# A change to a kernel

A Trainium2 kernel in raw Bass. Each change is traced through the code before it is run; then its result is given, and at the end why.

## The inputs

From the reference program:

~~~python
kernel_name = 'mk_gnn_ffn_d1_gnn_r32_57d9bd'
~~~

The reference program's inputs, by name, type and shape:

~~~text
x: float32 [3125, 256]
src: int32 [53125]
dst: int32 [53125]
edge_type_16: int32 [53125]
edge_weight1: float32 [53125, 1]
L0_gnn_weight: float32 [16, 256, 256]
L0_ffn_Wr: float32 [256, 8]
L0_ffn_br: float32 [8]
L0_ffn_W1: float32 [8, 256, 512]
L0_ffn_b1: float32 [8, 512]
L0_ffn_W2: float32 [8, 512, 256]
L0_ffn_b2: float32 [8, 256]
L0_ffn_gamma: float32 [256]
L0_ffn_beta: float32 [256]
~~~

## The kernel

This version passes the check below. Parts that the changes do not touch are left out, as marked.

~~~python
import numpy as np
import concourse.bass as bass
from concourse import mybir
from contextlib import ExitStack
F32 = mybir.dt.float32
F32R = mybir.dt.float32r
I32 = mybir.dt.int32
U32 = mybir.dt.uint32
ALU = mybir.AluOpType
ACT = mybir.ActivationFunctionType
AX = mybir.AxisListType
P = 128
N_NODES, D = 3125, 256
N_RELS = 16
N_EDGES = 53125
N_EXPERTS, D_FF, TOP_K = 8, 512, 2
LN_EPS = 1e-5
CAPACITY = float(-(-N_NODES * 5 // (4 * N_EXPERTS)))
KH = D // P
NT = -(-N_NODES // P)
LAST = N_NODES - (NT - 1) * P
CHUNK = 512
NCH = -(-N_EDGES // CHUNK)
CT = CHUNK // P
TAIL = N_EDGES - (NCH - 1) * CHUNK
NO_NODE = 1 << 19
N_TILES = NCH * CT
GT = 3
NGR = -(-N_TILES // GT)
WINS = (11, 15, 17)
PLACE = (0, 5, 11)
WK = max(WINS) * N_RELS
GN = PLACE[-1] + WINS[-1]
GN_LAST = PLACE[1] + WINS[1]
RN = 3 * P
RW = RN + GN
FRONT = 32
PACE = N_NODES * GT * P / N_EDGES
def drift(g):
    return min(GN, 10 + 2 * min(g, NGR - 1 - g))
def first_node(g):
    return PACE * g - drift(g)
def last_node(g):
    return min(PACE * g + drift(g) + GN - 1, N_NODES - 1 + GN)
GROUPS_FOR = [min([g for g in range(1, NGR) if first_node(g) >= P * (t + 1)] + [NGR]) for t in range(NT)]
TILES_BEFORE = [max(0, int(last_node(g) - RN) // P + 1) if last_node(g) >= RN else 0 for g in range(NGR)]
CROSSES = [int(PACE * g + drift(g) + GN) // RN > int(max(0, first_node(g))) // RN for g in range(NGR)]
UNITS = N_RELS * KH
PER_GROUP = 6
def plan():
    at, out = 0, []
    for g in range(NGR):
        start = at
        while at < NT * UNITS and at - start < PER_GROUP and GROUPS_FOR[at // UNITS] < g:
            at += 1
        out.append((start, at))
    out.append((at, NT * UNITS))
    return out
PLAN = plan()
DONE_AT = [next(g for g in range(NGR + 1) if PLAN[g][1] >= (t + 1) * UNITS) for t in range(NT)]
assert all(TILES_BEFORE[g] == 0 or DONE_AT[TILES_BEFORE[g] - 1] <= g for g in range(NGR))
XBLOCKS = ((0, 3), (3, 8), (8, 14), (14, 19), (19, 23), (23, NT))
TG = 2 * P
NG = -(-NT * P // TG)
NF = D_FF // P
NQ = TOP_K * NF
NU = NQ // 2
ACOLS = NG * TG
KEYS = P * N_RELS
NEWTON = 11
assert NT % 2 == 1 and NG == 13
def gnn_ffn(nc, x_in, src_in, dst_in, rel_in, norm_in, w_in, wr_in, br_in, w1_in, b1_in, w2_in, b2_in,
            gamma_in, beta_in, out):
    xn_d = nc.dram_tensor("xn_d", [NT * P, D], F32, kind="Internal").ap()
    xn_tiles = xn_d.rearrange("(t p) d -> p t d", p=P)
    ctx = ExitStack()
    with ctx:
        base = [16512]
        def region(nbytes):
            at = base[0]
            base[0] = at + -(-nbytes // 32) * 32
            assert base[0] <= nc.sbuf_usable_end, base[0]
            return at
        def at(name, shape, dtype, offset):
            return nc.alloc_sbuf_tensor_at(name, shape, dtype, offset=offset)
        def sb(name, shape, dtype=F32):
            return at(name, shape, dtype, region(4 * int(np.prod(shape[1:]))))
        def sem(name):
            return ctx.enter_context(nc.semaphore(name))
        x = sb("x", [P, NT, D])
        acc = sb("acc", [P, KH, ACOLS])
        r_xl = region(4 * 2 * NG * D)
        xl = at("xl", [P, 2 * NG, D], F32, r_xl)
        w0 = at("w0", [P, NGR], F32, r_xl)
        b1_rows = at("b1_rows", [N_EXPERTS * NF, P], F32, r_xl + 576)
        fl = at("fl", [P, 2, N_TILES], F32, r_xl + 1088)
        fl_row = at("fl_row", [1, 8, NGR + 1], F32, r_xl + 4416)
        ident = sb("ident", [P, P])
        ones = sb("ones", [P, P])
        minus_half = sb("minus_half", [P, 6])
# ... lines 101 to 136 left out
        iota = sb("iota", [P, WK])
        place0 = sb("place0", [1, NGR], I32)
        place1 = sb("place1", [1, NGR], I32)
        flag = sb("flag", [1, 2], I32)
        fl_col = sb("fl_col", [P, 2])
        norm_flat = norm_col[:].rearrange("p c j -> p (c j)")
        idx_flat = idx_col[:].rearrange("p c j -> p (c j)")
        key_flat = key_col[:].rearrange("p c j -> p (c j)")
# ... lines 145 to 149 left out
        xn = at("xn", [P, NT, D], F32, r_agg)
# ... lines 151 to 164 left out
        agg = ring[:, FRONT:FRONT + KH * N_RELS * RW].rearrange("p (h r n) -> p h r n", h=KH, r=N_RELS)
# ... lines 166 to 195 left out
        ps = ctx.enter_context(nc.psum_tensor("ps", [P, 8, 512], F32))
        bank = [ps[:, i, :] for i in range(8)]
        win_flat = bank[7][:, 0:N_TILES]
        x_in_sem = [sem(f"x_in{b}") for b in range(len(XBLOCKS))]
        src_here, dst_here, rel_here, norm_here = sem("src_here"), sem("dst_here"), sem("rel_here"), sem("norm_here")
        consts_in, bc_in, w_here = sem("consts_in"), sem("bc_in"), sem("w_here")
        x_zeroed, rows_filled, ident_ready = sem("x_zeroed"), sem("rows_filled"), sem("ident_ready")
        pool_step, consts_ready = sem("pool_step"), sem("consts_ready")
        stat1_ready, mv1_ready, rstd1_ready, nb1_ready, xn_ready = (
            sem("stat1_ready"), sem("mv1_ready"), sem("rstd1_ready"), sem("nb1_ready"), sem("xn_ready"))
        xn_stored = sem("xn_stored")
        floats_ready, meta_tp, idx_ready_sem, meta_copied, dve_meta = (
            sem("floats_ready"), sem("meta_tp"), sem("idx_copied"), sem("meta_copied"), sem("dve_meta"))
        dst_ready, w0_ps, flag_cols, flag_ps, places_ready, keys_ready, flag_ready = (
            sem("dst_ready"), sem("w0_ps"), sem("flag_cols"), sem("flag_ps"), sem("places_ready"),
            sem("keys_ready"), sem("flag_ready"))
        gathered = [sem(f"gathered{k}") for k in range(4 * GT)]
        hi_ready, lo_ready, sel_ready = sem("hi_ready"), sem("lo_ready"), sem("sel_ready")
# ... lines 214 to 218 left out
        xl_ready, xl_tp, xlt_ready = sem("xl_ready"), sem("xl_tp"), sem("xlt_ready")
# ... lines 220 to 222 left out
        fb_evac, fb_transformed, fb_x, fb_ln, fb_xl, fb_tp, fb_xlt, fb_keys, fb_kept, fb_closed = (
            sem("fb_evac"), sem("fb_transformed"), sem("fb_x"), sem("fb_ln"), sem("fb_xl"), sem("fb_tp"),
            sem("fb_xlt"), sem("fb_keys"), sem("fb_kept"), sem("fb_closed"))
# ... lines 226 to 232 left out
        b1_tp, b1t_ready, b1s_ready = sem("b1_tp"), sem("b1t_ready"), sem("b1s_ready")
# ... lines 234 to 239 left out
        rstd3_ready, zg_ready, xb_ready, o_ready = (
            sem("rstd3_ready"), sem("zg_ready"), sem("xb_ready"), sem("o_ready"))
        out_written = [sem("out_written0"), sem("out_written1")]
        HALVES = (slice(0, D_FF // 2), slice(D_FF // 2, D_FF))
        full = LAST // 16 * 16
        def tiles_of(g):
            return range(GT * g, min(GT * g + GT, N_TILES))
        def sums(g):
            return ps[:, 2 * (g % 2):2 * (g % 2) + 2, :]
        def rows_of(t):
            return LAST if t == NT - 1 else P
        block = ctx.enter_context(nc.Block())
        def nop_waits(engine):
            engine.nop(nofuse=True)
        def flat(a):
            return a.rearrange("(c e) -> c e", e=CHUNK)
        @block.sync
        def _(sp):
            for b, (t0, t1) in enumerate(XBLOCKS):
                end = min(t1, NT - 1)
                sp.dma_start(x[:, t0:end, :], x_in[t0 * P:end * P, :].rearrange("(t p) d -> p t d", p=P)
                             ).then_inc(x_in_sem[b], 16)
            sp.wait_ge(x_zeroed, 1)
            sp.dma_start(x[0:full, NT - 1, :], x_in[(NT - 1) * P:(NT - 1) * P + full, :]).then_inc(x_in_sem[-1], 16)
            sp.dma_start(x[full:LAST, NT - 1, :], x_in[(NT - 1) * P + full:N_NODES, :]).then_inc(x_in_sem[-1], 16)
            for b, (t0, t1) in enumerate(XBLOCKS):
                sp.wait_ge(xn_ready, t1)
                sp.dma_start(xn_tiles[:, t0:t1, :], xn[:, t0:t1, :]).then_inc(xn_stored, 16)
            for r in range(N_RELS):
                sp.dma_start(w[:, r, :, :], w_in[r].rearrange("(h p) o -> p h o", p=P)).then_inc(w_here, 16)
            sp.dma_start(b1_rows[:], b1_in.rearrange("e (j p) -> (e j) p", p=P)).then_inc(consts_in, 16)
            sp.dma_start(wr[:], wr_in.rearrange("(h p) e -> p h e", p=P)).then_inc(consts_in, 16)
            sp.dma_start(br[:], br_in.unsqueeze(0)).then_inc(consts_in, 16)
            sp.dma_start(gamma[:], gamma_in.unsqueeze(0).to_broadcast([P, D])).then_inc(bc_in, 16)
            sp.dma_start(beta[:], beta_in.unsqueeze(0).to_broadcast([P, D])).then_inc(bc_in, 16)
            sp.wait_ge(summed, NGR)
            for e in range(N_EXPERTS):
                sp.dma_start(w1_all[:, e, :, :], w1_in[e].rearrange("(h p) f -> p h f", p=P)).then_inc(w1_in_sem, 16)
            sp.wait_ge(flag_ready, 1)
            general = sp.value_load(flag[0:1, 0:1], min_val=0, max_val=1)
            with sp.If(general):
                sp.wait_ge(xl_ready, NT)
                sp.dma_start(x[:, 0:NT - 1, :], x_in[0:(NT - 1) * P, :].rearrange("(t p) d -> p t d", p=P)
                             ).then_inc(fb_x, 16)
                sp.dma_start(x[0:LAST, NT - 1, :], x_in[(NT - 1) * P:N_NODES, :]).then_inc(fb_x, 16)
            sp.wait_ge(idx_ready, 1)
            for k in range(TOP_K):
                e = sp.value_load(top_i[0:1, k:k + 1], min_val=0, max_val=N_EXPERTS - 1)
                sp.dma_start(w2_raw[:, k * NF:(k + 1) * NF, :], w2_in.rearrange("e (j p) d -> e p j d", p=P)[e]
                             ).then_inc(w2_got[k], 16)
                sp.dma_start(b2_pair[0:1, k, :], b2_in[bass.ds(e, 1), :]).then_inc(b2_got, 16)
            def store_out(gi, b, full_group):
                sp.wait_ge(o_ready, gi + 1)
                if full_group:
                    sp.dma_start(out[bass.ds(gi * TG, TG), :].rearrange("(s p) d -> p s d", p=P),
                                 o[:, b, :, :]).then_inc(out_written[b], 16)
                else:
                    sp.dma_start(out[gi * TG:gi * TG + full, :], o[0:full, b, 0, :]).then_inc(out_written[b], 16)
                    sp.dma_start(out[gi * TG + full:N_NODES, :], o[full:LAST, b, 0, :]).then_inc(out_written[b], 16)
            with sp.Fori(0, NG // 2 - 1) as i:
                for b in range(2):
                    store_out(2 * i + b, b, True)
            store_out(NG - 3, 0, True)
            store_out(NG - 2, 1, True)
            store_out(NG - 1, 0, False)
            sp.wait_ge(out_written[0], 16 * (NG // 2) + 32)
            sp.wait_ge(out_written[1], 16 * (NG // 2))
        @block.gpsimd
        def _(pool):
            steps = [0]
            def after(ins):
                steps[0] += 1
                ins.then_inc(pool_step, 1)
                pool.wait_ge(pool_step, steps[0])
            cut = NCH // 32 * 32
            nc.gpsimd.memset(src_rows[cut:NCH, :], 0).then_inc(rows_filled, 1)
            nc.gpsimd.memset(dst_rows[cut:NCH, :], NO_NODE).then_inc(rows_filled, 1)
            nc.gpsimd.memset(rel_rows[cut:NCH, :], 0).then_inc(rows_filled, 1)
            nc.gpsimd.memset(norm_rows[cut:NCH, :], 0.0).then_inc(rows_filled, 1)
            pool.wait_ge(rows_filled, 4)
            nc.gpsimd.memset(x[:, NT - 1, :], 0.0).then_inc(x_zeroed, 1)
            nc.gpsimd.memset(eps[:], LN_EPS)
            nc.gpsimd.memset(minus_half[:], -0.5)
            after(nc.gpsimd.memset(ident[:], 0.0))
# ... lines 324 to 326 left out
            after(nc.gpsimd.iota(iota_i[:], [[1, WK]], base=0, channel_multiplier=0))
            nc.gpsimd.tensor_copy(iota[:], iota_i[:]).then_inc(consts_ready, 1)
            for b, (t0, t1) in enumerate(XBLOCKS):
                pool.wait_ge(mv1_ready, t1)
                after(nc.gpsimd.tensor_tensor(ve1[:, t0:t1], mv1[:, t0:t1, 1], eps[:, 0:t1 - t0], ALU.add))
                nc.gpsimd.tensor_tensor(rstd1[:, t0:t1], ve1[:, t0:t1], minus_half[:, 0:t1 - t0], ALU.pow
                                        ).then_inc(rstd1_ready, 1)
            nc.gpsimd.memset(acc[:, :, NT * P:ACOLS], 0.0)
            pool.wait_ge(xn_stored, 16 * len(XBLOCKS))
            pool.wait_ge(idx_ready_sem, 1)
            for gr in range(NGR):
                if gr >= 4:
                    pool.wait_ge(lo_ready, GT * (gr - 4) + GT)
                nop_waits(pool)
                for j in tiles_of(gr):
                    slot = j % (4 * GT)
# ... lines 343 to 345 left out
                    ).then_inc(gathered[slot], 16)
            pool.wait_ge(flag_ready, 1)
            general = pool.value_load(flag[0:1, 0:1], min_val=0, max_val=1)
            with pool.If(general):
                pool.wait_ge(transformed, NT)
                pool.wait_ge(xl_ready, NT)
                nc.gpsimd.memset(fb_zero[:], 0.0)
                nc.gpsimd.iota(fb_int[:], [[1, KEYS]], base=0, channel_multiplier=0).then_inc(fb_const, 1)
                pool.wait_ge(fb_const, 1)
                nc.gpsimd.tensor_copy(fb_iota[:], fb_int[:]).then_inc(fb_const, 1)
                with pool.Fori(0, NT) as t:
                    with pool.Fori(0, NCH) as c:
# ... lines 358 to 370 left out
            def rstd_pool(var, out_ap, n, half, ready, step_at, count=1):
                nc.gpsimd.tensor_tensor(var_eps[:, 0:n], var, eps[:, 0:n], ALU.add).then_inc(pool_step, 1)
                pool.wait_ge(pool_step, step_at)
                nc.gpsimd.tensor_tensor(out_ap, var_eps[:, 0:n], half, ALU.pow).then_inc(ready, count)
            def add_b2(gi, n):
                cols = xl[:, bass.ds(gi * 2, n), :]
                nc.gpsimd.tensor_tensor(cols, cols, b2c[:].unsqueeze(1).to_broadcast([P, n, D]), ALU.add
                                        ).then_inc(xlb_ready, 1)
            def rstd_out(gi, b, n, step_at):
                pool.wait_ge(mv3_ready, gi + 1)
                rstd_pool(mv3[:, b, 0:n, 1], rstd3[:, bass.ds(gi * 2, n)], n, minus_half[:, 0:n],
                          rstd3_ready, step_at)
            def add_beta(gi, n):
                cols = x[:, bass.ds(gi * 2, n), :]
                nc.gpsimd.tensor_tensor(cols, cols, beta[:].unsqueeze(1).to_broadcast([P, n, D]), ALU.add
                                        ).then_inc(xb_ready, 1)
# ... lines 387 to 424 left out
            def load_rows(rows, src, here):
                nc.scalar.dma_start(rows[0:cut, :], flat(src[0:cut * CHUNK])).then_inc(here, 16)
                nc.scalar.dma_start(rows[cut:end, :], flat(src[cut * CHUNK:end * CHUNK])).then_inc(here, 16)
                nc.scalar.dma_start(rows[end:NCH, 0:TAIL], src[end * CHUNK:N_EDGES].unsqueeze(0)).then_inc(here, 16)
# ... lines 429 to 434 left out
            def tile_cols(b):
                return bank[b][:, 0:CT * NCH].rearrange("p (j c) -> p c j", j=CT)
# ... lines 437 to 578 left out
        def _(dve):
# ... lines 580 to 582 left out
            V = nc.vector
            meta = [0]
            def after(ins):
                meta[0] += 1
                ins.then_inc(dve_meta, 1)
                dve.wait_ge(dve_meta, meta[0])
            def tile_cols(b):
                return bank[b][:, 0:CT * NCH].rearrange("p (j c) -> p c j", j=CT)
            def stats(b):
                t0, t1 = XBLOCKS[b]
                dve.wait_ge(x_in_sem[b], 48 if t1 == NT else 16)
                for t in range(t0, t1):
                    V.bn_stats(stat1[:, t, :], x[:, t, :]).then_inc(stat1_ready, 1)
                dve.wait_ge(stat1_ready, t1)
                nop_waits(dve)
                for t in range(t0, t1):
                    V.bn_aggr(mv1[:, t, :], stat1[:, t, :]).then_inc(mv1_ready, 1)
# ... lines 600 to 633 left out
            for i in range(GT):
                n = len(range(i, N_TILES, GT))
                V.scalar_tensor_tensor(out=win_flat[:, i:N_TILES:GT], in0=key_flat[:, i:N_TILES:GT],
                                       scalar=float(-N_RELS * PLACE[i]), in1=w0[:, 0:n], op0=ALU.add,
                                       op1=ALU.subtract).then_inc(keys_ready, 1)
            dve.wait_ge(keys_ready, GT)
            def places():
                p0, wraps, pl = fl_row[:, 0, 0:NGR], fl_row[:, 1, 0:NGR], fl_row[:, 2, 0:NGR]
                after(V.tensor_scalar(p0, w0[0:1, :], 1.0 / N_RELS, float(N_NODES - 1), ALU.mult, ALU.min))
                after(V.tensor_scalar(wraps, p0, float(RN), None, ALU.is_ge))
                for m in range(2, -(-N_NODES // RN)):
                    after(V.scalar_tensor_tensor(out=wraps, in0=p0, scalar=float(RN * m), in1=wraps, op0=ALU.is_ge,
                                                 op1=ALU.add))
                after(V.scalar_tensor_tensor(out=pl, in0=wraps, scalar=float(-RN), in1=p0, op0=ALU.mult, op1=ALU.add))
                V.tensor_copy(place0[:], pl).then_inc(dve_meta, 1)
                V.tensor_scalar(place1[:], pl, float(FRONT - RN), float(FRONT - GN), ALU.add, ALU.max).then_inc(dve_meta, 1)
                meta[0] += 2
                dve.wait_ge(dve_meta, meta[0])
                dve.sem_inc(places_ready, 1)
            def misses():
                a, b = fl[:, 0, :], fl[:, 1, :]
                after(V.tensor_scalar(a, key_flat, float(N_RELS * N_NODES), None, ALU.is_lt))
                for i in range(GT):
                    V.scalar_tensor_tensor(out=a[:, i:N_TILES:GT], in0=win_flat[:, i:N_TILES:GT],
                                           scalar=float(N_RELS * WINS[i]), in1=a[:, i:N_TILES:GT], op0=ALU.is_ge,
                                           op1=ALU.mult).then_inc(dve_meta, 1)
                meta[0] += GT
                dve.wait_ge(dve_meta, meta[0])
                after(V.scalar_tensor_tensor(out=a, in0=win_flat, scalar=0.0, in1=a, op0=ALU.is_lt, op1=ALU.max))
                n = GT * (NGR - 1)
                for i in range(GT):
                    V.scalar_tensor_tensor(out=b[:, i:n:GT], in0=key_flat[:, i:n:GT], scalar=float(-N_RELS),
                                           in1=w0[:, 1:NGR], op0=ALU.add, op1=ALU.is_ge).then_inc(dve_meta, 1)
                meta[0] += GT
                dve.wait_ge(dve_meta, meta[0])
                after(V.tensor_tensor(a[:, 0:n], a[:, 0:n], b[:, 0:n], ALU.max))
                V.tensor_reduce(fl_col[:, 0:1], a, AX.X, ALU.max).then_inc(flag_cols, 1)
                row = lambda k, n=NGR: fl_row[:, k, 0:n]
                first = w0[0:1, :]
                after(V.tensor_scalar(row(3), iota[0:1, 0:NGR], -N_RELS * PACE, None, ALU.mult))
                after(V.tensor_tensor(row(3), row(3), first, ALU.add))
                after(V.scalar_tensor_tensor(out=row(3), in0=row(3), scalar=-1.0, in1=row(3), op0=ALU.mult, op1=ALU.max))
                after(V.tensor_scalar(row(4), iota[0:1, 0:NGR], 2.0 * N_RELS, 10.0 * N_RELS, ALU.mult, ALU.add))
                after(V.tensor_scalar(row(5), iota[0:1, 0:NGR], -2.0 * N_RELS, (10.0 + 2 * (NGR - 1)) * N_RELS,
                                      ALU.mult, ALU.add))
                after(V.scalar_tensor_tensor(out=row(4), in0=row(4), scalar=float(GN * N_RELS), in1=row(5), op0=ALU.min,
                                             op1=ALU.min))
                after(V.tensor_tensor(row(4), row(3), row(4), ALU.is_gt))
                after(V.tensor_tensor(row(5, NGR - 1), first[:, 1:NGR], first[:, 0:NGR - 1], ALU.subtract))
                after(V.tensor_scalar(row(6, NGR - 1), row(5, NGR - 1), float((GN - 1) * N_RELS), None, ALU.is_gt))
                after(V.scalar_tensor_tensor(out=row(6, NGR - 1), in0=row(5, NGR - 1), scalar=0.0, in1=row(6, NGR - 1),
                                             op0=ALU.is_lt, op1=ALU.max))
                after(V.tensor_tensor(row(4, NGR - 1), row(4, NGR - 1), row(6, NGR - 1), ALU.max))
                after(V.tensor_scalar(row(7, 1), first[:, 0:1], 0.0, None, ALU.is_gt))
                after(V.tensor_tensor(row(4, 1), row(4, 1), row(7, 1), ALU.max))
                V.tensor_reduce(fl_col[0:1, 1:2], row(4), AX.X, ALU.max).then_inc(flag_cols, 1)
            def choose(gr):
                n = len(tiles_of(gr))
                if gr >= 2:
                    dve.wait_ge(summed, gr - 1)
                V.tensor_tensor(sel[:, gr % 2, 0:n, :], iota[:].unsqueeze(1).to_broadcast([P, n, WK]),
                                win_flat[:, GT * gr:GT * gr + n].unsqueeze(2).to_broadcast([P, n, WK]), ALU.is_equal
                                ).then_inc(sel_ready, 1)
            def split_lo(j):
                dve.wait_ge(hi_ready, j + 1)
                V.scalar_tensor_tensor(out=lo[:, j % (2 * GT), :], in0=gath[:, j % (4 * GT), :],
                                       scalar=norm_flat[:, j:j + 1], in1=hi[:, j % (2 * GT), :].bitcast(F32),
                                       op0=ALU.mult, op1=ALU.subtract).then_inc(lo_ready, 1)
            def carry(gr):
                at0 = dve.value_load(place0[0:1, gr:gr + 1], min_val=0, max_val=RN - 1)
                dve.wait_ge(summed, gr + 1)
                dve.wait_ge(evacuated, gr)
                node = sums(gr)[:, :, 0:N_RELS]
                V.tensor_tensor(node, node, agg[:, :, :, bass.ds(at0, 1)].rearrange("p h r n -> p h (r n)"), ALU.add
                                ).then_inc(carried, 1)
            def add_messages(t):
                dve.wait_ge(transformed, t + 1)
                n = rows_of(t)
                V.tensor_tensor(x[0:n, t, :], x[0:n, t, :], bank[4 + t % 2][0:n, 0:D], ALU.add).then_inc(x1_ready, 1)
            def spread(t):
                dve.wait_ge(x1_ready, t + 1)
                nop_waits(dve)
                V.bn_stats(stat2[:, t % 2, :], x[:, t, :]).then_inc(stat2_ready, 1)
# ... lines 717 to 720 left out
            def half_variance(t):
                dve.wait_ge(mv2_ready, t + 1)
                V.tensor_scalar(half_ve[:, t % 2:t % 2 + 1], mv2[:, t % 2, 1:2], -0.5, -0.5 * LN_EPS, ALU.mult, ALU.add)
            def invert(t):
                dve.wait_ge(root_ready, t + 1)
                V.reciprocal(rec2[:, t % 2:t % 2 + 1], root2[:, t % 2:t % 2 + 1]).then_inc(rec_ready, 1)
            def refine(t):
                b = slice(t % 2, t % 2 + 1)
                dve.wait_ge(rec_ready, t + 1)
                V.tensor_scalar(m2[:, b], half_ve[:, b], rec2[:, b], rec2[:, b], ALU.mult, ALU.mult).then_inc(m_ready, 1)
# ... lines 731 to 741 left out
            for gr in range(NGR):
                choose(gr)
                if gr == 0:
                    places()
                tiles = tiles_of(gr)
                split_lo(tiles[0])
                for t in range(NT):
                    if gr == DONE_AT[t] + 3:
# ... lines 750 to 769 left out
                        spread(t)
                    if gr == DONE_AT[t] + 3:
                        refine(t)
                if gr == 1:
                    misses()
                if gr == 4:
                    dve.wait_ge(flag_ps, 1)
                    V.tensor_scalar(flag[:, 0:1], bank[6][0:1, 64:65], 0.5, None, ALU.is_gt).then_inc(flag_ready, 1)
            carry(NGR - 1)
            for t in range(NT):
                if DONE_AT[t] + 2 >= NGR:
# ... lines 781 to 790 left out
            def reciprocal_root(t, var, ve, y, m):
# ... lines 792 to 802 left out
                assert n[0] == NEWTON
            dve.wait_ge(flag_ready, 1)
            general = dve.value_load(flag[0:1, 0:1], min_val=0, max_val=1)
            with dve.If(general):
                dve.wait_ge(fb_const, 2)
                dve.wait_ge(fb_x, 32)
                with dve.Fori(0, NT) as t:
                    with dve.Fori(0, NCH) as c:
                        for k in range(CT):
# ... lines 812 to 816 left out
                            V.scalar_tensor_tensor(out=fb_lo[:], in0=fb_gath[:, k, :], scalar=norm_col[:, bass.ds(c, 1), k],
                                                   in1=fb_hi[:].bitcast(F32), op0=ALU.mult, op1=ALU.subtract
                                                   ).then_inc(fb_split_lo, 1)
                    dve.wait_ge(fb_sel_ready, (t + 1) * N_TILES)
                    V.tensor_scalar(key_flat, key_flat, float(-KEYS), None, ALU.add).then_inc(fb_keys, 1)
                    dve.wait_ge(fb_keys, t + 1)
                    tile = x[:, bass.ds(t, 1), :].rearrange("p a d -> p (a d)")
                    dve.wait_ge(fb_transformed, t + 1)
                    V.tensor_tensor(tile, tile, bank[0][:, 0:D], ALU.add).then_inc(fb_ln, 1)
                    dve.wait_ge(fb_ln, t * (NEWTON + 3) + 1)
                    nop_waits(dve)
# ... lines 828 to 911 left out
            def norm_out(gi, b, n):
                dve.wait_ge(rstd3_ready, gi + 1)
                dve.wait_ge(xb_ready, gi + 1)
                for s in range(n):
                    V.scalar_tensor_tensor(out=z[:, b, s, :], in0=z[:, b, s, :], scalar=mv3[:, b, s, 0:1],
                                           in1=gamma[:], op0=ALU.subtract, op1=ALU.mult).then_inc(zg_ready, 1)
                if not isinstance(gi, int) or gi >= 2:
                    dve.wait_ge(out_written[b], gi * 8 - (8 * b))
                for s in range(n):
                    dve.wait_ge(zg_ready, gi * 2 + (s + 1))
                    last = V.scalar_tensor_tensor(out=o[:, b, s, :], in0=z[:, b, s, :],
# ... lines 923 to 953 left out
        def _(pe):
# ... lines 955 to 997 left out
            def transform(units):
                for u in range(*units):
                    t, k = divmod(u, UNITS)
                    if k == 0:
                        pe.wait_ge(evacuated, GROUPS_FOR[t])
                        if t >= 2:
                            pe.wait_ge(x1_ready, t - 1)
                    if t == 0 and k == 0:
                        pe.wait_ge(w_here, 16 * N_RELS)
                    r, h = divmod(k, KH)
                    col = t * P % RN
                    n = rows_of(t)
                    done = mm(bank[4 + t % 2][0:n, 0:D], agg[:, h, r, col:col + n], w[:, r, h, :], start=k == 0,
                              stop=k == UNITS - 1)
                    if k == UNITS - 1:
                        done.then_inc(transformed, 1)
# ... lines 1014 to 1019 left out
            for gr in range(NGR):
# ... lines 1021 to 1025 left out
                if gr == 2:
                    pe.wait_ge(consts_in, 48)
                    nc.tensor.transpose(bank[6][:, 0:N_EXPERTS * NF], b1_rows[:],
                                        ident[0:N_EXPERTS * NF, 0:N_EXPERTS * NF]).then_inc(b1_tp, 1)
                if gr == 3:
                    pe.wait_ge(flag_cols, 2)
                    pe.wait_ge(b1t_ready, 1)
                    mm(bank[6][0:1, 64:65], fl_col[:, 0:1], ones[:, 0:1], start=True, stop=False)
                    mm(bank[6][0:1, 64:65], fl_col[0:1, 1:2], ones[0:1, 0:1], start=False, stop=True
                       ).then_inc(flag_ps, 1)
            for t in range(NT):
                if DONE_AT[t] == NGR:
                    transform((max(PLAN[NGR][0], t * UNITS), (t + 1) * UNITS))
# ... lines 1039 to 1121 left out
_INS = ['x', 'src', 'dst', 'edge_type_16', 'edge_weight1', 'L0_gnn_weight', 'L0_ffn_Wr', 'L0_ffn_br', 'L0_ffn_W1',
        'L0_ffn_b1', 'L0_ffn_W2', 'L0_ffn_b2', 'L0_ffn_gamma', 'L0_ffn_beta']
def build(nc, shapes):
    args = [nc.dram_tensor(f"in_{n}_dram", s, d, kind="ExternalInput").ap() for n, (s, d) in shapes.items()]
    args.append(nc.dram_tensor("out_0_dram", (N_NODES, D), F32, kind="ExternalOutput").ap())
    gnn_ffn(nc, *args)
# ... lines 1128 to 1136 left out
~~~

## The check

Each version is built for the chip and then run in the instruction-level simulator with its race detector on. The run must end, and the outputs must be finite and agree with the reference within bounds. A version can fail by a data race, a semaphore race, a deadlock, NaN or inf, wrong values, a read of memory that it has not written, or a refusal by the build. The simulator fills memory that was never written with NaN and refuses most reads of bytes that still belong to an earlier tile.

## Change 1, to the kernel above

~~~diff
--- before.py
+++ after.py
@@ -17,8 +17,9 @@
 LN_EPS = 1e-5
 CAPACITY = float(-(-N_NODES * 5 // (4 * N_EXPERTS)))
 KH = D // P
-NT = -(-N_NODES // P)
-LAST = N_NODES - (NT - 1) * P
+OFF = P // 2
+NT = -(-(N_NODES + OFF) // P)
+LAST = N_NODES + OFF - (NT - 1) * P
 CHUNK = 512
 NCH = -(-N_EDGES // CHUNK)
 CT = CHUNK // P
@@ -42,21 +43,22 @@
     return PACE * g - drift(g)
 def last_node(g):
     return min(PACE * g + drift(g) + GN - 1, N_NODES - 1 + GN)
-GROUPS_FOR = [min([g for g in range(1, NGR) if first_node(g) >= P * (t + 1)] + [NGR]) for t in range(NT)]
-TILES_BEFORE = [max(0, int(last_node(g) - RN) // P + 1) if last_node(g) >= RN else 0 for g in range(NGR)]
-CROSSES = [int(PACE * g + drift(g) + GN) // RN > int(max(0, first_node(g))) // RN for g in range(NGR)]
+GROUPS_FOR = [min([g for g in range(1, NGR) if first_node(g) + OFF >= P * (t + 1)] + [NGR]) for t in range(NT)]
+TILES_BEFORE = [max(0, int(last_node(g) + OFF - RN) // P + 1) if last_node(g) + OFF >= RN else 0 for g in range(NGR)]
+CROSSES = [int(PACE * g + drift(g) + GN + OFF) // RN > int(max(0, first_node(g)) + OFF) // RN for g in range(NGR)]
 UNITS = N_RELS * KH
 PER_GROUP = 6
 def plan():
     at, out = 0, []
     for g in range(NGR):
         start = at
-        while at < NT * UNITS and at - start < PER_GROUP and GROUPS_FOR[at // UNITS] < g:
+        while at < NT * UNITS and at - start < PER_GROUP and GROUPS_FOR[at // UNITS] < g + (at < UNITS):
             at += 1
         out.append((start, at))
     out.append((at, NT * UNITS))
     return out
 PLAN = plan()
+FIRST_CHECK = 20
 DONE_AT = [next(g for g in range(NGR + 1) if PLAN[g][1] >= (t + 1) * UNITS) for t in range(NT)]
 assert all(TILES_BEFORE[g] == 0 or DONE_AT[TILES_BEFORE[g] - 1] <= g for g in range(NGR))
 XBLOCKS = ((0, 3), (3, 8), (8, 14), (14, 19), (19, 23), (23, NT))
@@ -72,7 +74,7 @@
 def gnn_ffn(nc, x_in, src_in, dst_in, rel_in, norm_in, w_in, wr_in, br_in, w1_in, b1_in, w2_in, b2_in,
             gamma_in, beta_in, out):
     xn_d = nc.dram_tensor("xn_d", [NT * P, D], F32, kind="Internal").ap()
-    xn_tiles = xn_d.rearrange("(t p) d -> p t d", p=P)
+    xn_tiles = xn_d[P - OFF:NT * P - OFF, :].rearrange("(t p) d -> p t d", p=P)
     ctx = ExitStack()
     with ctx:
         base = [16512]
@@ -91,10 +93,11 @@
         acc = sb("acc", [P, KH, ACOLS])
         r_xl = region(4 * 2 * NG * D)
         xl = at("xl", [P, 2 * NG, D], F32, r_xl)
-        w0 = at("w0", [P, NGR], F32, r_xl)
-        b1_rows = at("b1_rows", [N_EXPERTS * NF, P], F32, r_xl + 576)
-        fl = at("fl", [P, 2, N_TILES], F32, r_xl + 1088)
-        fl_row = at("fl_row", [1, 8, NGR + 1], F32, r_xl + 4416)
+        r_check = r_xl + 4 * 16 * D
+        w0 = at("w0", [P, NGR], F32, r_check)
+        b1_rows = at("b1_rows", [N_EXPERTS * NF, P], F32, r_check + 576)
+        fl = at("fl", [P, 2, N_TILES], F32, r_check + 1088)
+        fl_row = at("fl_row", [1, 8, NGR + 1], F32, r_check + 4416)
         ident = sb("ident", [P, P])
         ones = sb("ones", [P, P])
         minus_half = sb("minus_half", [P, 6])
@@ -200,6 +203,7 @@
         src_here, dst_here, rel_here, norm_here = sem("src_here"), sem("dst_here"), sem("rel_here"), sem("norm_here")
         consts_in, bc_in, w_here = sem("consts_in"), sem("bc_in"), sem("w_here")
         x_zeroed, rows_filled, ident_ready = sem("x_zeroed"), sem("rows_filled"), sem("ident_ready")
+        ring_zeroed = sem("ring_zeroed")
         pool_step, consts_ready = sem("pool_step"), sem("consts_ready")
         stat1_ready, mv1_ready, rstd1_ready, nb1_ready, xn_ready = (
             sem("stat1_ready"), sem("mv1_ready"), sem("rstd1_ready"), sem("nb1_ready"), sem("xn_ready"))
@@ -253,18 +257,24 @@
             engine.nop(nofuse=True)
         def flat(a):
             return a.rearrange("(c e) -> c e", e=CHUNK)
+        def rows_in(t0, t1):
+            return x_in[t0 * P - OFF:t1 * P - OFF, :].rearrange("(t p) d -> p t d", p=P)
         @block.sync
         def _(sp):
             for b, (t0, t1) in enumerate(XBLOCKS):
-                end = min(t1, NT - 1)
-                sp.dma_start(x[:, t0:end, :], x_in[t0 * P:end * P, :].rearrange("(t p) d -> p t d", p=P)
-                             ).then_inc(x_in_sem[b], 16)
-            sp.wait_ge(x_zeroed, 1)
-            sp.dma_start(x[0:full, NT - 1, :], x_in[(NT - 1) * P:(NT - 1) * P + full, :]).then_inc(x_in_sem[-1], 16)
-            sp.dma_start(x[full:LAST, NT - 1, :], x_in[(NT - 1) * P + full:N_NODES, :]).then_inc(x_in_sem[-1], 16)
+                if b == 0:
+                    sp.dma_start(x[OFF:P, 0, :], x_in[0:P - OFF, :]).then_inc(x_in_sem[0], 16)
+                first, end = max(t0, 1), min(t1, NT - 1)
+                sp.dma_start(x[:, first:end, :], rows_in(first, end)).then_inc(x_in_sem[b], 16)
+            sp.wait_ge(x_zeroed, 2)
+            sp.dma_start(x[0:full, NT - 1, :], x_in[N_NODES - LAST:N_NODES - LAST + full, :]).then_inc(x_in_sem[-1], 16)
+            sp.dma_start(x[full:LAST, NT - 1, :], x_in[N_NODES - LAST + full:N_NODES, :]).then_inc(x_in_sem[-1], 16)
             for b, (t0, t1) in enumerate(XBLOCKS):
                 sp.wait_ge(xn_ready, t1)
-                sp.dma_start(xn_tiles[:, t0:t1, :], xn[:, t0:t1, :]).then_inc(xn_stored, 16)
+                if b == 0:
+                    sp.dma_start(xn_d[0:P - OFF, :], xn[OFF:P, 0, :]).then_inc(xn_stored, 16)
+                first = max(t0, 1)
+                sp.dma_start(xn_tiles[:, first - 1:t1 - 1, :], xn[:, first:t1, :]).then_inc(xn_stored, 16)
             for r in range(N_RELS):
                 sp.dma_start(w[:, r, :, :], w_in[r].rearrange("(h p) o -> p h o", p=P)).then_inc(w_here, 16)
             sp.dma_start(b1_rows[:], b1_in.rearrange("e (j p) -> (e j) p", p=P)).then_inc(consts_in, 16)
@@ -279,30 +289,32 @@
             general = sp.value_load(flag[0:1, 0:1], min_val=0, max_val=1)
             with sp.If(general):
                 sp.wait_ge(xl_ready, NT)
-                sp.dma_start(x[:, 0:NT - 1, :], x_in[0:(NT - 1) * P, :].rearrange("(t p) d -> p t d", p=P)
-                             ).then_inc(fb_x, 16)
-                sp.dma_start(x[0:LAST, NT - 1, :], x_in[(NT - 1) * P:N_NODES, :]).then_inc(fb_x, 16)
+                sp.dma_start(x[OFF:P, 0, :], x_in[0:P - OFF, :]).then_inc(fb_x, 16)
+                sp.dma_start(x[:, 1:NT - 1, :], rows_in(1, NT - 1)).then_inc(fb_x, 16)
+                sp.dma_start(x[0:LAST, NT - 1, :], x_in[N_NODES - LAST:N_NODES, :]).then_inc(fb_x, 16)
             sp.wait_ge(idx_ready, 1)
             for k in range(TOP_K):
                 e = sp.value_load(top_i[0:1, k:k + 1], min_val=0, max_val=N_EXPERTS - 1)
                 sp.dma_start(w2_raw[:, k * NF:(k + 1) * NF, :], w2_in.rearrange("e (j p) d -> e p j d", p=P)[e]
                              ).then_inc(w2_got[k], 16)
                 sp.dma_start(b2_pair[0:1, k, :], b2_in[bass.ds(e, 1), :]).then_inc(b2_got, 16)
-            def store_out(gi, b, full_group):
+            def store_out(gi, b):
                 sp.wait_ge(o_ready, gi + 1)
-                if full_group:
-                    sp.dma_start(out[bass.ds(gi * TG, TG), :].rearrange("(s p) d -> p s d", p=P),
-                                 o[:, b, :, :]).then_inc(out_written[b], 16)
-                else:
-                    sp.dma_start(out[gi * TG:gi * TG + full, :], o[0:full, b, 0, :]).then_inc(out_written[b], 16)
-                    sp.dma_start(out[gi * TG + full:N_NODES, :], o[full:LAST, b, 0, :]).then_inc(out_written[b], 16)
-            with sp.Fori(0, NG // 2 - 1) as i:
+                sp.dma_start(out[bass.ds(gi * TG - OFF, TG), :].rearrange("(s p) d -> p s d", p=P),
+                             o[:, b, :, :]).then_inc(out_written[b], 16)
+            sp.wait_ge(o_ready, 1)
+            sp.dma_start(out[0:P - OFF, :], o[OFF:P, 0, 0, :]).then_inc(out_written[0], 16)
+            sp.dma_start(out[P - OFF:TG - OFF, :], o[:, 0, 1, :]).then_inc(out_written[0], 16)
+            store_out(1, 1)
+            with sp.Fori(1, NG // 2 - 1) as i:
                 for b in range(2):
-                    store_out(2 * i + b, b, True)
-            store_out(NG - 3, 0, True)
-            store_out(NG - 2, 1, True)
-            store_out(NG - 1, 0, False)
-            sp.wait_ge(out_written[0], 16 * (NG // 2) + 32)
+                    store_out(2 * i + b, b)
+            store_out(NG - 3, 0)
+            store_out(NG - 2, 1)
+            sp.wait_ge(o_ready, NG)
+            sp.dma_start(out[N_NODES - LAST:N_NODES - LAST + full, :], o[0:full, 0, 0, :]).then_inc(out_written[0], 16)
+            sp.dma_start(out[N_NODES - LAST + full:N_NODES, :], o[full:LAST, 0, 0, :]).then_inc(out_written[0], 16)
+            sp.wait_ge(out_written[0], 16 * (NG // 2) + 48)
             sp.wait_ge(out_written[1], 16 * (NG // 2))
         @block.gpsimd
         def _(pool):
@@ -317,6 +329,7 @@
             nc.gpsimd.memset(rel_rows[cut:NCH, :], 0).then_inc(rows_filled, 1)
             nc.gpsimd.memset(norm_rows[cut:NCH, :], 0.0).then_inc(rows_filled, 1)
             pool.wait_ge(rows_filled, 4)
+            nc.gpsimd.memset(x[0:OFF, 0, :], 0.0).then_inc(x_zeroed, 1)
             nc.gpsimd.memset(x[:, NT - 1, :], 0.0).then_inc(x_zeroed, 1)
             nc.gpsimd.memset(eps[:], LN_EPS)
             nc.gpsimd.memset(minus_half[:], -0.5)
@@ -332,7 +345,7 @@
                 nc.gpsimd.tensor_tensor(rstd1[:, t0:t1], ve1[:, t0:t1], minus_half[:, 0:t1 - t0], ALU.pow
                                         ).then_inc(rstd1_ready, 1)
             nc.gpsimd.memset(acc[:, :, NT * P:ACOLS], 0.0)
-            pool.wait_ge(xn_stored, 16 * len(XBLOCKS))
+            pool.wait_ge(xn_stored, 16 * len(XBLOCKS) + 16)
             pool.wait_ge(idx_ready_sem, 1)
             for gr in range(NGR):
                 if gr >= 4:
@@ -349,6 +362,7 @@
             with pool.If(general):
                 pool.wait_ge(transformed, NT)
                 pool.wait_ge(xl_ready, NT)
+                nc.gpsimd.memset(x[0:OFF, 0, :], 0.0).then_inc(x_zeroed, 1)
                 nc.gpsimd.memset(fb_zero[:], 0.0)
                 nc.gpsimd.iota(fb_int[:], [[1, KEYS]], base=0, channel_multiplier=0).then_inc(fb_const, 1)
                 pool.wait_ge(fb_const, 1)
@@ -590,7 +604,9 @@
                 return bank[b][:, 0:CT * NCH].rearrange("p (j c) -> p c j", j=CT)
             def stats(b):
                 t0, t1 = XBLOCKS[b]
-                dve.wait_ge(x_in_sem[b], 48 if t1 == NT else 16)
+                if b == 0:
+                    dve.wait_ge(x_zeroed, 1)
+                dve.wait_ge(x_in_sem[b], 48 if t1 == NT else 32 if b == 0 else 16)
                 for t in range(t0, t1):
                     V.bn_stats(stat1[:, t, :], x[:, t, :]).then_inc(stat1_ready, 1)
                 dve.wait_ge(stat1_ready, t1)
@@ -640,53 +656,66 @@
             def places():
                 p0, wraps, pl = fl_row[:, 0, 0:NGR], fl_row[:, 1, 0:NGR], fl_row[:, 2, 0:NGR]
                 after(V.tensor_scalar(p0, w0[0:1, :], 1.0 / N_RELS, float(N_NODES - 1), ALU.mult, ALU.min))
-                after(V.tensor_scalar(wraps, p0, float(RN), None, ALU.is_ge))
-                for m in range(2, -(-N_NODES // RN)):
-                    after(V.scalar_tensor_tensor(out=wraps, in0=p0, scalar=float(RN * m), in1=wraps, op0=ALU.is_ge,
+                after(V.tensor_scalar(wraps, p0, float(RN - OFF), None, ALU.is_ge))
+                for m in range(2, -(-(N_NODES + OFF) // RN)):
+                    after(V.scalar_tensor_tensor(out=wraps, in0=p0, scalar=float(RN * m - OFF), in1=wraps, op0=ALU.is_ge,
                                                  op1=ALU.add))
                 after(V.scalar_tensor_tensor(out=pl, in0=wraps, scalar=float(-RN), in1=p0, op0=ALU.mult, op1=ALU.add))
-                V.tensor_copy(place0[:], pl).then_inc(dve_meta, 1)
-                V.tensor_scalar(place1[:], pl, float(FRONT - RN), float(FRONT - GN), ALU.add, ALU.max).then_inc(dve_meta, 1)
+                V.tensor_scalar(place0[:], pl, float(OFF), None, ALU.add).then_inc(dve_meta, 1)
+                V.tensor_scalar(place1[:], pl, float(OFF + FRONT - RN), float(FRONT - GN), ALU.add, ALU.max
+                                ).then_inc(dve_meta, 1)
                 meta[0] += 2
                 dve.wait_ge(dve_meta, meta[0])
                 dve.sem_inc(places_ready, 1)
-            def misses():
+            def misses(part):
                 a, b = fl[:, 0, :], fl[:, 1, :]
-                after(V.tensor_scalar(a, key_flat, float(N_RELS * N_NODES), None, ALU.is_lt))
-                for i in range(GT):
-                    V.scalar_tensor_tensor(out=a[:, i:N_TILES:GT], in0=win_flat[:, i:N_TILES:GT],
-                                           scalar=float(N_RELS * WINS[i]), in1=a[:, i:N_TILES:GT], op0=ALU.is_ge,
-                                           op1=ALU.mult).then_inc(dve_meta, 1)
-                meta[0] += GT
-                dve.wait_ge(dve_meta, meta[0])
-                after(V.scalar_tensor_tensor(out=a, in0=win_flat, scalar=0.0, in1=a, op0=ALU.is_lt, op1=ALU.max))
                 n = GT * (NGR - 1)
-                for i in range(GT):
-                    V.scalar_tensor_tensor(out=b[:, i:n:GT], in0=key_flat[:, i:n:GT], scalar=float(-N_RELS),
-                                           in1=w0[:, 1:NGR], op0=ALU.add, op1=ALU.is_ge).then_inc(dve_meta, 1)
-                meta[0] += GT
-                dve.wait_ge(dve_meta, meta[0])
-                after(V.tensor_tensor(a[:, 0:n], a[:, 0:n], b[:, 0:n], ALU.max))
-                V.tensor_reduce(fl_col[:, 0:1], a, AX.X, ALU.max).then_inc(flag_cols, 1)
-                row = lambda k, n=NGR: fl_row[:, k, 0:n]
+                row = lambda k, m=NGR: fl_row[:, k, 0:m]
                 first = w0[0:1, :]
-                after(V.tensor_scalar(row(3), iota[0:1, 0:NGR], -N_RELS * PACE, None, ALU.mult))
-                after(V.tensor_tensor(row(3), row(3), first, ALU.add))
-                after(V.scalar_tensor_tensor(out=row(3), in0=row(3), scalar=-1.0, in1=row(3), op0=ALU.mult, op1=ALU.max))
-                after(V.tensor_scalar(row(4), iota[0:1, 0:NGR], 2.0 * N_RELS, 10.0 * N_RELS, ALU.mult, ALU.add))
-                after(V.tensor_scalar(row(5), iota[0:1, 0:NGR], -2.0 * N_RELS, (10.0 + 2 * (NGR - 1)) * N_RELS,
-                                      ALU.mult, ALU.add))
-                after(V.scalar_tensor_tensor(out=row(4), in0=row(4), scalar=float(GN * N_RELS), in1=row(5), op0=ALU.min,
-                                             op1=ALU.min))
-                after(V.tensor_tensor(row(4), row(3), row(4), ALU.is_gt))
-                after(V.tensor_tensor(row(5, NGR - 1), first[:, 1:NGR], first[:, 0:NGR - 1], ALU.subtract))
-                after(V.tensor_scalar(row(6, NGR - 1), row(5, NGR - 1), float((GN - 1) * N_RELS), None, ALU.is_gt))
-                after(V.scalar_tensor_tensor(out=row(6, NGR - 1), in0=row(5, NGR - 1), scalar=0.0, in1=row(6, NGR - 1),
-                                             op0=ALU.is_lt, op1=ALU.max))
-                after(V.tensor_tensor(row(4, NGR - 1), row(4, NGR - 1), row(6, NGR - 1), ALU.max))
-                after(V.tensor_scalar(row(7, 1), first[:, 0:1], 0.0, None, ALU.is_gt))
-                after(V.tensor_tensor(row(4, 1), row(4, 1), row(7, 1), ALU.max))
-                V.tensor_reduce(fl_col[0:1, 1:2], row(4), AX.X, ALU.max).then_inc(flag_cols, 1)
+                if part == 0:
+                    after(V.tensor_scalar(a, key_flat, float(N_RELS * N_NODES), None, ALU.is_lt))
+                elif part == 1:
+                    for i in range(GT):
+                        V.scalar_tensor_tensor(out=a[:, i:N_TILES:GT], in0=win_flat[:, i:N_TILES:GT],
+                                               scalar=float(N_RELS * WINS[i]), in1=a[:, i:N_TILES:GT], op0=ALU.is_ge,
+                                               op1=ALU.mult).then_inc(dve_meta, 1)
+                    meta[0] += GT
+                    dve.wait_ge(dve_meta, meta[0])
+                elif part == 2:
+                    after(V.scalar_tensor_tensor(out=a, in0=win_flat, scalar=0.0, in1=a, op0=ALU.is_lt, op1=ALU.max))
+                elif part == 3:
+                    for i in range(GT):
+                        V.scalar_tensor_tensor(out=b[:, i:n:GT], in0=key_flat[:, i:n:GT], scalar=float(-N_RELS),
+                                               in1=w0[:, 1:NGR], op0=ALU.add, op1=ALU.is_ge).then_inc(dve_meta, 1)
+                    meta[0] += GT
+                    dve.wait_ge(dve_meta, meta[0])
+                elif part == 4:
+                    after(V.tensor_tensor(a[:, 0:n], a[:, 0:n], b[:, 0:n], ALU.max))
+                elif part == 5:
+                    V.tensor_reduce(fl_col[:, 0:1], a, AX.X, ALU.max).then_inc(flag_cols, 1)
+                elif part == 6:
+                    after(V.tensor_scalar(row(3), iota[0:1, 0:NGR], -N_RELS * PACE, None, ALU.mult))
+                    after(V.tensor_tensor(row(3), row(3), first, ALU.add))
+                    after(V.scalar_tensor_tensor(out=row(3), in0=row(3), scalar=-1.0, in1=row(3), op0=ALU.mult,
+                                                 op1=ALU.max))
+                elif part == 7:
+                    after(V.tensor_scalar(row(4), iota[0:1, 0:NGR], 2.0 * N_RELS, 10.0 * N_RELS, ALU.mult, ALU.add))
+                    after(V.tensor_scalar(row(5), iota[0:1, 0:NGR], -2.0 * N_RELS, (10.0 + 2 * (NGR - 1)) * N_RELS,
+                                          ALU.mult, ALU.add))
+                    after(V.scalar_tensor_tensor(out=row(4), in0=row(4), scalar=float(GN * N_RELS), in1=row(5),
+                                                 op0=ALU.min, op1=ALU.min))
+                elif part == 8:
+                    after(V.tensor_tensor(row(4), row(3), row(4), ALU.is_gt))
+                    after(V.tensor_tensor(row(5, NGR - 1), first[:, 1:NGR], first[:, 0:NGR - 1], ALU.subtract))
+                    after(V.tensor_scalar(row(6, NGR - 1), row(5, NGR - 1), float((GN - 1) * N_RELS), None, ALU.is_gt))
+                elif part == 9:
+                    after(V.scalar_tensor_tensor(out=row(6, NGR - 1), in0=row(5, NGR - 1), scalar=0.0,
+                                                 in1=row(6, NGR - 1), op0=ALU.is_lt, op1=ALU.max))
+                    after(V.tensor_tensor(row(4, NGR - 1), row(4, NGR - 1), row(6, NGR - 1), ALU.max))
+                    after(V.tensor_scalar(row(7, 1), first[:, 0:1], 0.0, None, ALU.is_gt))
+                elif part == 10:
+                    after(V.tensor_tensor(row(4, 1), row(4, 1), row(7, 1), ALU.max))
+                    V.tensor_reduce(fl_col[0:1, 1:2], row(4), AX.X, ALU.max).then_inc(flag_cols, 1)
             def choose(gr):
                 n = len(tiles_of(gr))
                 if gr >= 2:
@@ -743,6 +772,8 @@
                 choose(gr)
                 if gr == 0:
                     places()
+                    dve.wait_ge(xn_stored, 16 * len(XBLOCKS) + 16)
+                    V.memset(agg[:, :, :, 0:OFF], 0.0).then_inc(ring_zeroed, 1)
                 tiles = tiles_of(gr)
                 split_lo(tiles[0])
                 for t in range(NT):
@@ -770,11 +801,10 @@
                         spread(t)
                     if gr == DONE_AT[t] + 3:
                         refine(t)
-                if gr == 1:
-                    misses()
-                if gr == 4:
+                misses(gr - FIRST_CHECK)
+                if gr == FIRST_CHECK + 14:
                     dve.wait_ge(flag_ps, 1)
-                    V.tensor_scalar(flag[:, 0:1], bank[6][0:1, 64:65], 0.5, None, ALU.is_gt).then_inc(flag_ready, 1)
+                    V.tensor_scalar(flag[:, 0:1], bank[6][0:1, 384:385], 0.5, None, ALU.is_gt).then_inc(flag_ready, 1)
             carry(NGR - 1)
             for t in range(NT):
                 if DONE_AT[t] + 2 >= NGR:
@@ -805,7 +835,10 @@
             general = dve.value_load(flag[0:1, 0:1], min_val=0, max_val=1)
             with dve.If(general):
                 dve.wait_ge(fb_const, 2)
-                dve.wait_ge(fb_x, 32)
+                dve.wait_ge(fb_x, 48)
+                dve.wait_ge(x_zeroed, 3)
+                V.tensor_scalar(key_flat, key_flat, float(OFF * N_RELS), None, ALU.add).then_inc(fb_keys, 1)
+                dve.wait_ge(fb_keys, 1)
                 with dve.Fori(0, NT) as t:
                     with dve.Fori(0, NCH) as c:
                         for k in range(CT):
@@ -819,7 +852,7 @@
                                                    ).then_inc(fb_split_lo, 1)
                     dve.wait_ge(fb_sel_ready, (t + 1) * N_TILES)
                     V.tensor_scalar(key_flat, key_flat, float(-KEYS), None, ALU.add).then_inc(fb_keys, 1)
-                    dve.wait_ge(fb_keys, t + 1)
+                    dve.wait_ge(fb_keys, t + 2)
                     tile = x[:, bass.ds(t, 1), :].rearrange("p a d -> p (a d)")
                     dve.wait_ge(fb_transformed, t + 1)
                     V.tensor_tensor(tile, tile, bank[0][:, 0:D], ALU.add).then_inc(fb_ln, 1)
@@ -916,7 +949,7 @@
                     V.scalar_tensor_tensor(out=z[:, b, s, :], in0=z[:, b, s, :], scalar=mv3[:, b, s, 0:1],
                                            in1=gamma[:], op0=ALU.subtract, op1=ALU.mult).then_inc(zg_ready, 1)
                 if not isinstance(gi, int) or gi >= 2:
-                    dve.wait_ge(out_written[b], gi * 8 - (8 * b))
+                    dve.wait_ge(out_written[b], gi * 8 - 8 if b else gi * 8 + 16)
                 for s in range(n):
                     dve.wait_ge(zg_ready, gi * 2 + (s + 1))
                     last = V.scalar_tensor_tensor(out=o[:, b, s, :], in0=z[:, b, s, :],
@@ -1004,6 +1037,7 @@
                             pe.wait_ge(x1_ready, t - 1)
                     if t == 0 and k == 0:
                         pe.wait_ge(w_here, 16 * N_RELS)
+                        pe.wait_ge(ring_zeroed, 1)
                     r, h = divmod(k, KH)
                     col = t * P % RN
                     n = rows_of(t)
@@ -1027,11 +1061,10 @@
                     pe.wait_ge(consts_in, 48)
                     nc.tensor.transpose(bank[6][:, 0:N_EXPERTS * NF], b1_rows[:],
                                         ident[0:N_EXPERTS * NF, 0:N_EXPERTS * NF]).then_inc(b1_tp, 1)
-                if gr == 3:
+                if gr == FIRST_CHECK + 12:
                     pe.wait_ge(flag_cols, 2)
-                    pe.wait_ge(b1t_ready, 1)
-                    mm(bank[6][0:1, 64:65], fl_col[:, 0:1], ones[:, 0:1], start=True, stop=False)
-                    mm(bank[6][0:1, 64:65], fl_col[0:1, 1:2], ones[0:1, 0:1], start=False, stop=True
+                    mm(bank[6][0:1, 384:385], fl_col[:, 0:1], ones[:, 0:1], start=True, stop=False)
+                    mm(bank[6][0:1, 384:385], fl_col[0:1, 1:2], ones[0:1, 0:1], start=False, stop=True
                        ).then_inc(flag_ps, 1)
             for t in range(NT):
                 if DONE_AT[t] == NGR:
~~~

### Trace

1. Hunks in order.
   - Constants: OFF=64, NT, LAST, GROUPS_FOR, TILES_BEFORE, CROSSES, `plan`, FIRST_CHECK=20.
   - `xn_tiles` starts at row 64. `w0`, `b1_rows`, `fl`, `fl_row` move to `r_check`. New semaphore `ring_zeroed`.
   - SP: x loads, xn stores, fallback loads and output stores, all shifted by 64 rows.
   - Pool: memset of `x[0:OFF,0,:]`, `xn_stored` count, fallback memset.
   - DVE: `stats` waits, `places`, `misses` in 11 parts, memset of `agg[:,:,:,0:OFF]`, flag at group 34 from bank 6 column 384, fallback counts, `norm_out` wait.
   - PE: wait on `ring_zeroed`, flag matmuls at group 32.

2. Constants. (3125+64)/128 gives NT=25, so NG=13 and the NT/NG assert holds. LAST=117, full=112, NCH=104, N_TILES=416, NGR=139, PACE=22.588, RN=384, GN=28.

3. Does the plan assert hold? GROUPS_FOR[0]: 22.588·4−18=72.35≥64, while g=3 gives 51.8, hence 4. With `g + (at < UNITS)`, tile 0 runs in groups 4 to 9, so DONE_AT[0]=9. TILES_BEFORE first becomes 1 at g=12 (271+28+27+64=390≥384). Middle: GROUPS_FOR[3]=22, DONE_AT[3]=28, needed by group 29; DONE_AT[4]=33, needed by 35. End: DONE_AT[22]=135, and TILES_BEFORE reaches 23 only at 138. The assert holds.

4. Does PE hang at group 4 on `evacuated` ≥ 4? That needs groups 0 to 3 evacuated. `carry(3)` waits `summed` 4 and `evacuated` 3, and group 3 was summed in PE's previous trip. `choose(4)` waits only `summed` 3. No printed line makes group 3's evacuation depend on group 4's sum. The evacuate body is left out; the printed chain has no cycle.

5. x input. Block 0: `x[64:128,0]` from rows 0..63, then `rows_in(1,3)` = rows 64..319. Increments 32, wait 32. Last block: `rows_in(23,24)` = 2880..3007, then 3008..3119 and 3120..3124. Increments 48, wait 48. The head memset covers partitions 0..63 only, disjoint from the DMA; SP waits `x_zeroed` 2 before the tail loads.

6. Can `x_zeroed` ≥ 1 be met by the tail memset instead of the head one? The Trainium skill's GPSIMD page says each core starts instruction N+1 only after its own share of N, and an instruction completes when all eight cores are done. The head memset, issued first, therefore completes first.

7. xn stores. `xn[64:128,0]` goes to rows 0..63; tile t goes to 64+128(t−1). Blocks write `xn_tiles` 0..1 up to 22..23, out of 24 tiles. Seven DMAs give 112, which is what Pool and DVE wait for. Rows 3136..3199 stay unwritten, but sources are nodes or the padded 0, so none is gathered.

8. Ring positions. `wraps` counts thresholds 384m−64 for m=1..8; 8·384−64=3008<3125 and m=9 is beyond. `pl` lies in [−64,320), so place0 lies in [0,384), inside the `value_load` bounds. place1=max(place0−352,4), the former relation. First node: place0=64. CROSSES first holds at g=12 (391≥384), the same group that requires tile 0 transformed.

9. Who writes columns 0..63 before tile 0 reads them? The DVE memset. It may destroy xn, whose bytes share the region, but `dve.wait_ge(xn_stored, 16 * len(XBLOCKS) + 16)` comes first. The early group evacuations write from column 64 up. PE waits `ring_zeroed`, and the later wrap into columns 0.. follows tile 0's transform. Hence no NaN and no race; zero columns give zero messages to the 64 false rows, and x there is zero.

10. Scratch move. xl is 1024 bytes per tile; `r_check` is tile 16. The scratch needs 4416+8·140·4=8896 bytes, ending inside tile 24 of 26. Its last readers run by group 30. With DONE_AT near 5.67t+10, tile 16 is finished near group 100, so xl reaches it long after. The region total does not grow.

11. `misses(gr - FIRST_CHECK)`: negative parts and parts above 10 match no branch. Parts 0 to 10 keep the old instruction order, each with its `after` or counted wait, except for the two `tensor_reduce` calls, which raise `flag_cols`; rows 3 to 7 of `fl_row` and `a`, `b` are touched by nothing else printed. `flag_cols` reaches 2 at part 10, group 30; PE waits for it at group 32; DVE reads at 34. DVE reaches part 10 in group 30 without needing PE beyond `summed` 30, so no cycle appears.

12. Bank 6: could the flag matmuls collide with another engine there? The removed `b1t_ready` wait guarded a copy made about thirty groups earlier; the group chain of sums, carries and evacuations orders it if that copy sits in the ACT or DVE loop. Column 384 suggests that xl transposes use the low columns; their group and bank are in left-out lines. Tiles 3 and 4 finish at 28 and 33, near groups 32 to 34, so this remains a residual risk and not a shown fault. `start=True` there clears has_written bits, which the PSUM page says does not clear data; nothing printed accumulates in bank 6 at that time.

13. Output. gi=0: rows 0..63 and 64..191, 32 increments. gi=1: 192..447. The loop i=1..4 gives gi=2..9, then 10, 11, and 12 with rows 3008..3124. Semaphore 0: 32+5·16+32=144, wait 144. Semaphore 1: 96, wait 96.

14. `norm_out` wait: b=0, gi=2 needs 32, supplied by gi=0; gi=4 needs 48; gi=12 needs 112. b=1, gi=3 needs 16. If a symbolic loop began at gi=0, the wait would be 16 and would hang. The guard `not isinstance(gi, int) or gi >= 2` makes sense only if trips 0 and 1 are Python integers; the calling loop is left out.

15. Fallback: fb_x is 3·16=48; the keys get one extra increment, waited as 1 and then t+2; `x_zeroed` reaches 3. Keys rise by 64·16, matching tile t's window. Consistent, and skipped for flag 0.

16. Routing: false rows number 64+11=75, as many as the old tail's 128−53=75, and their x is zero. The router lines are left out, so index-based masking cannot be excluded.

17. Weighing: all printed counts, addresses and orders agree. The riskiest new access is the memset over the ring, closed by the `xn_stored` wait before it and the `ring_zeroed` wait after it. The leftover doubts are bank 6 near group 32 and the first symbolic `gi`. The forecast is a pass.

Verdict before the run: it passes the check (chance of passing: 70 in 100).

### Result

The version failed with a data race.

~~~text
PsumBankConflict: PSUM bank conflict (core 0): Activation READ(ps) and the earlier DVE READ(ps) both use PSUM bank 6, partitions 0-31, and nothing orders them: the earlier instruction is DVE instruction #308 and engine Activation is only synchronized with DVE instructions through #307.
Prior Instruction I-7659 : DVE TensorScalarPtr wait:S[flag_ps]>=1 out=[dt.int32@flag_97_set:[[2, 1], [1, 1]]] in=[dt.float32@ps_set+3456:[[4096, 1], [1, 1]], 0.5] op0=AluOpType.is_gt reverse0=False op1=AluOpType.bypass reverse1=False apply_transpose=False is_tensor_scalar_addr=False is_scalar_tensor_tensor=False is_tensor_tensor_scan=False negate_second_output=False  update:S[flag_ready]++1
Current Instruction I-3117 : ACT Activation wait:S[xl_tp]>=4 out=[dt.float32@acc_50_set+384:[[6656, 128], [1, 128]], dt.float32@mean_sum_65_set+3:[[50, 128], [1, 1]]] in=[dt.float32@ps_set+3072:[[4096, 128], [1, 128]], 0, 1, 0] func=ActivationFunctionType.Copy  update:S[xlt_ready]++1
~~~

## Trying a fix

The message names two reads of PSUM bank 6, partitions 0-31. DVE #308 reads the flag at 3456 = 6·512+384. The ACT Copy reads from 3072 and writes `acc` from column 384, so it moves tile 3 of `xl`; ACT knows DVE only through #307. Separate columns do not help. Change 1 moved the flag read to the end of trip 34. DONE_AT[3]=28, so `refine(3)` ran in trip 31 and tile 3's transposes and copy likely follow it. Nothing on ACT or PE waits for the read. Step 12 left this as a residual risk. A repair must put the flag's use of bank 6 after tile 2's copies and before `refine(3)`, on which tile 3's transposes depend. That also orders PE's next write.

~~~diff
--- before.py
+++ after.py
@@ -59,5 +59,5 @@
     return out
 PLAN = plan()
-FIRST_CHECK = 20
+FIRST_CHECK = 18
 DONE_AT = [next(g for g in range(NGR + 1) if PLAN[g][1] >= (t + 1) * UNITS) for t in range(NT)]
 assert all(TILES_BEFORE[g] == 0 or DONE_AT[TILES_BEFORE[g] - 1] <= g for g in range(NGR))
@@ -777,4 +777,7 @@
                 tiles = tiles_of(gr)
                 split_lo(tiles[0])
+                if gr == FIRST_CHECK + 13:
+                    dve.wait_ge(flag_ps, 1)
+                    V.tensor_scalar(flag[:, 0:1], bank[6][0:1, 384:385], 0.5, None, ALU.is_gt).then_inc(flag_ready, 1)
                 for t in range(NT):
                     if gr == DONE_AT[t] + 3:
@@ -803,7 +806,4 @@
                         refine(t)
                 misses(gr - FIRST_CHECK)
-                if gr == FIRST_CHECK + 14:
-                    dve.wait_ge(flag_ps, 1)
-                    V.tensor_scalar(flag[:, 0:1], bank[6][0:1, 384:385], 0.5, None, ALU.is_gt).then_inc(flag_ready, 1)
             carry(NGR - 1)
             for t in range(NT):
@@ -1064,4 +1064,5 @@
                 if gr == FIRST_CHECK + 12:
                     pe.wait_ge(flag_cols, 2)
+                    pe.wait_ge(evacuated, FIRST_CHECK + 12)
                     mm(bank[6][0:1, 384:385], fl_col[:, 0:1], ones[:, 0:1], start=True, stop=False)
                     mm(bank[6][0:1, 384:385], fl_col[0:1, 1:2], ones[0:1, 0:1], start=False, stop=True
~~~

The check's parts end in trip 28. PE sums the flag in trip 30 after 30 evacuations, which likely follow tile 2's copies, as DONE_AT[2]=22. DVE reads it in trip 31 before `refine(3)`, so tile 3's transposes and copies come later. Evacuating group 29 needs `carry(29)` and PE's trip 29, so no cycle appears. Left-out tile schedules and a second fault behind the first, such as the `norm_out` wait, remain the risks. Chance of passing: 77 in 100.

The patched version passed the check.

The run confirms the new place of the flag's matmuls and read, in the simulator; the patched version was not run on a chip. The patch cures the fault and keeps what change 1 set out to do. The check still comes later than in the first kernel, but its parts and matmuls run two trips earlier than in change 1, and its read moves from the end of trip 34 into trip 31. "Nothing on ACT or PE waits for the read" is too wide: lines of both are left out, and the message shows only no order for this copy. That tile 3's transposes depend on `refine(3)`, and that 30 evacuations follow tile 2's copies, are likewise guesses at left-out lines. "A repair must put" is too strict: a wait on `flag_ready` before PE's transposes of tile 3 would order the same accesses, provided that it closed no cycle. No run tested the new `evacuated` wait or the shift of `FIRST_CHECK` alone.

## Why change 1 failed

Two engines may not touch one PSUM bank in one 32-partition quadrant together. This is in the message and on the Trainium skill's PSUM page; reads against reads count.

In the passing kernel the flag's read came at group 4, before tile 0 was finished (group 13), so no finished tile had yet been transposed. The `b1t_ready` wait on PE covered the early use of the bank by the transpose of `b1_rows`.

On a chip an overlap would raise `PSUM_COLLISION` and could corrupt either read (not run).

The trace in hindsight. Step 12 stood at the right place and let it go. It looked at the old `b1t_ready` copy and the has_written bits, wrote "Column 384 suggests that xl transposes use the low columns", and left the matter as "a residual risk and not a shown fault". It did not say that other columns of the bank are no protection, and it did not look for a wait that orders the DVE read at group 34 against the reader of those transposes.

Printed code pointed to bank 6: `sums` takes banks 0 to 3, `transform` takes 4 and 5, and `win_flat` holds bank 7 through the group loop. Bank 6 was the one left for transposes of finished tiles, and the flag read had been moved from group 4 into that period.

Step 17 named bank 6 as a leftover doubt, yet called the memset over the ring the riskiest new access and forecast a pass; the moved flag read was the riskier one. The arithmetic of steps 2, 3, 8 and 13 recounts correctly. Step 14's doubt about a symbolic `gi` did not materialise: the patched version leaves those lines as they were and passes.

To carry over. When a PSUM read or write is moved in a kernel's schedule, list every other engine that uses that bank and quadrant in the new period and find the wait that orders each one; a different column of the bank is no protection.
